# A change to a kernel

A Trainium2 kernel in raw Bass. Each change is traced through the code before it is run; then its result is given, and at the end why.

## The inputs

From the reference program:

~~~python
kernel_name = 'mk_flamingo_gated_d4_seqx_r8_9e8736'
~~~

The reference program's inputs, by name, type and shape:

~~~text
x: float32 [16, 64, 128]
ctx_1024: float32 [16, 64, 128]
itok_BxS_8_8191: int32 [16, 64]
itok_BxS2_1_8191: int32 [16, 64]
mask_BxSxS2_if1: int32 [16, 64, 64]
mask_BxS2_bk0: bool [16, 64]
g_xattn: float32 [4]
g_ffn: float32 [4]
L0_xattn_W: float32 [128, 256]
L0_xattn_b: float32 [128]
L0_ffn_Wq: float32 [128, 256]
L0_ffn_bq: float32 [256]
L0_ffn_bn_gamma: float32 [32]
L0_ffn_bn_beta: float32 [32]
L0_ffn_sub_key0: float32 [32, 16]
L0_ffn_sub_key1: float32 [32, 16]
L0_ffn_expert_down: float32 [128, 128]
L0_ffn_expert_up: float32 [128, 128]
L1_xattn_W_q: float32 [128, 128]
L1_xattn_W_k: float32 [128, 128]
L1_xattn_W_v: float32 [128, 128]
L1_xattn_W_o: float32 [128, 128]
L1_ffn_rW1: float32 [64, 128]
L1_ffn_rb1: float32 [64]
L1_ffn_ln_g: float32 [64]
L1_ffn_ln_b: float32 [64]
L1_ffn_rW2: float32 [8, 64]
L1_ffn_rb2: float32 [8]
L1_ffn_qW: float32 [8, 128, 128]
L1_ffn_qb: float32 [8, 128]
L1_ffn_kW: float32 [8, 128, 128]
L1_ffn_kb: float32 [8, 128]
L1_ffn_vW: float32 [8, 128, 128]
L1_ffn_vb: float32 [8, 128]
L1_ffn_oW: float32 [8, 128, 128]
L1_ffn_ob: float32 [8, 128]
L2_xattn_Wq: float32 [128, 128]
L2_xattn_Wk: float32 [128, 128]
L2_xattn_Wv: float32 [128, 128]
L2_xattn_Wo: float32 [128, 128]
L2_ffn_gate_w: float32 [16, 128]
L2_ffn_w1: float32 [16, 64, 128]
L2_ffn_w3: float32 [16, 64, 128]
L2_ffn_w2: float32 [16, 128, 64]
L2_ffn_sw1: float32 [64, 128]
L2_ffn_sw3: float32 [64, 128]
L2_ffn_sw2: float32 [128, 64]
L3_xattn_ln_x_g: float32 [128]
L3_xattn_ln_x_b: float32 [128]
L3_xattn_ln_l_g: float32 [128]
L3_xattn_ln_l_b: float32 [128]
L3_xattn_q_gamma: float32 [64]
L3_xattn_k_gamma: float32 [64]
L3_xattn_W_q: float32 [128, 128]
L3_xattn_W_kv: float32 [128, 256]
L3_xattn_W_out: float32 [128, 128]
L3_xattn_b_out: float32 [128]
L3_ffn_fast_b: float32 [16, 16]
L3_ffn_w_fc: float32 [512, 128]
L3_ffn_w_proj: float32 [128, 512]
L3_ffn_u: float32 [512, 16]
L3_ffn_v: float32 [16, 128]
L3_ffn_gate: float32 []
~~~

## The kernel

This version passes the check below. Parts that the changes do not touch are left out, as marked.

~~~python
from contextlib import ExitStack
import numpy as np
import concourse.bass as bass
from concourse import mybir
F32 = mybir.dt.float32
I32 = mybir.dt.int32
BF16 = mybir.dt.bfloat16
ACT = mybir.ActivationFunctionType
ALU = mybir.AluOpType
AX = mybir.AxisListType
P = 128
BATCH, SEQ, DIM = 16, 64, 128
TOKENS = BATCH * SEQ
TILES = TOKENS // P
HEADS, HEAD_DIM = 16, 8
HALF = 512
PK_HEADS, PK_KEYS, PK_TOP = 8, 32, 4
# ... lines 18 to 20 left out
AE, AE_HID = 8, 64
FE, FE_HID, FE_TOP = 16, 64, 4
PAIRS = FE // 2 + 1
L_HEADS, L_DIM = 2, 64
KEYS = 2 * SEQ
HIDDEN, RANK = 512, 16
CHUNKS = HIDDEN // P
# ... lines 28 to 53 left out
PACK_COLS = _at
GROUPS = ["rows", "pk_up", "head_rows", "e_ob", "e_o", "sink", "f_w2", "b_gate"]
def group_ends():
    return [OFFSET[name][0] + OFFSET[name][1] for name in GROUPS]
def build(nc, d_x, d_ctx, d_ctxt, d_pack, d_gates, d_qpos, d_kpos, d_mask, d_keep, d_out):
    ctx = ExitStack()
    with ctx:
        def sb(name, cols, dt=F32):
            return ctx.enter_context(nc.sbuf_tensor(name, [P, cols], dt))
        def sem(name):
            return ctx.enter_context(nc.semaphore(name))
        bank = [ctx.enter_context(nc.psum_tensor(f"bank{i}", [P, HALF], F32)) for i in range(8)]
        pack = sb("pack", PACK_COLS)
        def W(name, a=0, n=None, rows=P):
            at, width = OFFSET[name]
            return pack[0:rows, at + a:at + a + (width if n is None else n)]
# ... lines 70 to 74 left out
        SCR = sb("scratch", 16384)
# ... lines 76 to 78 left out
        PB = sb("probs", 2 * HEADS * SEQ)
        PTB = sb("probsT", 2 * HEADS * SEQ)
# ... lines 81 to 110 left out
        row_at = {"b0": 0, "b3": P, "rb1": 2 * P, "rb2": 3 * P}
        in_x = sem("in_x")
# ... lines 113 to 120 stand in the diff
        var_ready = sem("var_ready")
        std_ready = sem("std_ready")
# ... lines 123 to 136 left out
            def link(self, ins):
                self.mark(ins)
                self.settle()
# ... lines 140 to 143 left out
        def half_rstd_pool(g, n, j):
            half = slice(4 * j, 4 * j + 4)
            g.wait_ge(var_ready, 2 * n + j + 1)
            g.tensor_scalar(shifted[:, half], MV[:, half, 1], EPS, None, ALU.add).then_inc(own_pool, 1)
# ... lines 148 to 158 left out
        def turn_scalar(a, n, banks=(0, 1)):
            for j in range(2):
                a.wait_ge(turned, 2 * n + j + 1)
                a.copy(HT[:, HALF * j:HALF * j + HALF], bank[banks[j]][:, :]).then_inc(ht_ready, 1)
# ... lines 163 to 185 left out
        def l0x_vector(v, o):
# ... lines 187 to 193 left out
            for j in range(2):
# ... lines 195 to 197 left out
                if j == 0:
                    v.wait_ge(in_pack[1], 16)
# ... lines 200 to 210 left out
        def l0x_tensor(pe):
            pe.wait_ge(in_pack[0], 16)
# ... lines 213 to 237 left out
        second = SCR[:, 8448:8960].rearrange("p (b h k) -> p b h k", b=2, h=PK_HEADS)
# ... lines 239 to 256 left out
        p0n = PTB[:, 0:TILES * PK_HEADS * PK_FAR]
        p0nt = p0n[:, :].rearrange("p (t h i) -> p t h i", t=TILES, h=PK_HEADS)
        knorm = PTB[:, 512:512 + 2 * PK_KEYS]
        pk_q, pk_qa = sem("pk_q"), sem("pk_qa")
# ... lines 261 to 265 left out
        pk_eh, pk_gelu, pk_out, pk_pwread = sem("pk_eh"), sem("pk_gelu"), sem("pk_out"), sem("pk_pwread")
# ... lines 267 to 272 stand in the diff
        AHEAD = 2
        def l0f_ahead_vector(v, o):
# ... lines 275 to 277 left out
            for t in range(TILES):
                here = slice(SEQ * t, SEQ * t + SEQ)
                v.scalar_tensor_tensor(ND[:, here], kpos[:, here], qposf[:, t:t + 1], MADD[:, here],
                                       ALU.subtract, ALU.add)
# ... lines 282 to 284 left out
        def l0f_spread_keys_vector(v, o):
# ... lines 286 to 288 left out
            v.tensor_tensor(keybd.rearrange("p (h k) -> p h k", h=4), W("pk_keys").rearrange("p (h k) -> p h k", h=4),
                            knorm[:, None, :].to_broadcast(shape), ALU.mult).then_inc(pk_keys, 1)
        def l0f_vector(v, o):
# ... lines 292 to 298 left out
            for j in range(2):
                for a_ in range(2):
                    v.wait_ge(pk_q, 2 * j + a_ + 1)
                    v.bn_stats(st[:, 2 * a_ + j, :], bank[4 + 2 * a_ + j][:, :]).then_inc(pk_moments, 1)
# ... lines 303 to 309 left out
            v.tensor_tensor(agg[:, :, 1], agg[:, :, 1], msq, ALU.add).then_inc(pk_rowstat, 1)
# ... lines 311 to 316 left out
            v.tensor_scalar(pkst[:, 34:35], qvar, EPS, None, ALU.add).then_inc(pk_qvar, 1)
            v.wait_ge(pk_qrstd, 1)
            scale, shift = pkst[:, 36:37], pkst[:, 37:38]
# ... lines 320 to 323 left out
            for j in range(2):
                here = slice(HALF * j, HALF * j + HALF)
                for a_ in range(2):
                    v.wait_ge(pk_qa, 2 * j + a_ + 1)
# ... lines 328 to 342 left out
            for step in range(TILES + 4):
                t = step
                if t < TILES:
# ... lines 346 to 357 left out
                    v.tensor_tensor(sx[:, t % 2, TOPS:TOPS + NEARS].rearrange("p (h i) -> p h i", h=PK_HEADS),
                                    raw0[:, :, 0:PK_FAR], rn[:, PK_GROUPS * t:PK_GROUPS * (t + 1)].rearrange("p (h c) -> p h c", c=2)[:, :, 0:1]
                                    .to_broadcast([P, PK_HEADS, PK_FAR]), ALU.mult).then_inc(pk_sx, 1)
# ... lines 361 to 367 left out
                if 0 <= t < TILES:
# ... lines 369 to 386 left out
                    v.tensor_reduce(far[:, t, PK_KEYS - 1:PK_KEYS], rem, AX.X, ALU.add).then_inc(pk_far, 1)
                    v.wait_ge(pk_p0, t + 1)
                    v.wait_ge(pk_far, t + 1)
                t = step - 3
# ... lines 391 to 398 left out
                t = step - 4
                if 0 <= t < TILES:
                    peer_to_x(v, t)
                if step == TILES:
                    next_stats_vector(v, o, 0, range(4))
                elif step == TILES + 1:
                    next_shift_vector(v, 0)
                    next_stats_vector(v, o, 1, (4, 5))
                elif step == TILES + 2:
                    next_stats_vector(v, o, 1, (6,))
                elif step == TILES + 3:
                    next_stats_vector(v, o, 1, (7,))
# ... lines 411 to 434 left out
        def next_turn_scalar(a, j):
            a.wait_ge(turned, 4 + j + 1)
            a.copy(HT[:, HALF * j:HALF * j + HALF], bank[4][:, :]).then_inc(ht_ready, 1)
        def keys_ahead_tensor(pe):
            pe.wait_ge(in_pack[2], REST)
# ... lines 440 to 444 left out
        def keys_ahead_scalar(a):
            for i in range(AHEAD):
                a.wait_ge(a_keys, i + 1)
                a.copy(KT[:, P * i:P * i + P], bank[5 + i][:, 0:P]).then_inc(a_k, 1)
# ... lines 449 to 454 left out
        def peer_to_x(v, t):
# ... lines 456 to 458 left out
            v.scalar_tensor_tensor(Xt[:, t, :], bank[UP_BANK[t % 2]][:, 0:P], gate[:, 1:2], Xt[:, t, :],
                                   ALU.mult, ALU.add).then_inc(pk_x, 1)
        def l0f_tensor(pe):
            pe.wait_ge(in_pack[1], 16)
# ... lines 463 to 465 left out
            pe.matmul(bank[2][:, 0:2 * P], W("ones"), keysq, start=True, stop=True).then_inc(pk_keysum, 1)
            for j in range(2):
                for a_ in range(2):
                    pe.wait_ge(ht_ready, 2 * 1 + j + 1)
                    pe.matmul(bank[4 + 2 * a_ + j][:, :], W("pk_wq", P * a_, P), HT[:, HALF * j:HALF * j + HALF],
# ... lines 471 to 476 left out
            agg = pkst[:, 24:28].rearrange("p (a c) -> p a c", a=2)
# ... lines 478 to 483 stand in the diff
                        pe.wait_ge(pk_last_sq, 1)
                    else:
                        pe.wait_ge(pk_sq, 2 * j + a_ + 1)
                    at = 64 * j + 32 * a_
                    ins = pe.matmul(bank[3][at:at + 32, :], W("pk_group"), sq[:, a_, HALF * j:HALF * j + HALF],
# ... lines 489 to 491 left out
            pe.wait_ge(pk_qa, 4)
            pe.wait_ge(pk_keys, 3)
            def scores(t):
# ... lines 495 to 497 left out
                for a_ in range(2):
                    ins = pe.matmul(bank[SCORE_BANK[t % 3]][:, 2 * P * a_:2 * P * a_ + 2 * P],
                                    qn[:, a_, P * t:P * t + P], keybd, start=True, stop=True)
# ... lines 501 to 508 left out
            for c in range(4):
                pe.wait_ge(pk_n2, c // 2 + 1)
# ... lines 511 to 517 stand in the diff
                if t + 3 < TILES:
                    scores(t + 3)
# ... lines 520 to 536 left out
        def l0f_scalar(a):
            a.wait_ge(pk_keys, 2)
            a.activation(knorm, knorm, ACT.Sqrt).then_inc(pk_keyr, 1)
            a.wait_ge(in_pack[1], 16)
            for j in range(2):
                for a_ in range(2):
                    a.wait_ge(pk_moments, 2 * j + a_ + 1)
                    a.activation(qa[:, a_, HALF * j:HALF * j + HALF], bank[4 + 2 * a_ + j][:, :], ACT.Identity,
# ... lines 545 to 561 stand in the diff
                a.wait_ge(pk_sx, 2 * t + 2)
                if t >= 2:
# ... lines 564 to 568 left out
                for h in range(PK_HEADS):
                    at = PK_GROUPS * t + 2 * h + 1
                    ins = a.activation(ex1[:, t % 2, h, :], raw[:, h, 1, :], ACT.Exp, scale=rn[:, at:at + 1])
# ... lines 572 to 574 left out
                        a.wait_ge(pk_eh, j + 1)
                        a.activation(gelu_t[:, HALF * j:HALF * j + HALF], bank[j][:, :], ACT.Gelu).then_inc(pk_gelu, 1)
# ... lines 577 to 582 stand in the diff
                    g.wait_ge(pk_p0, t + 1)
                    g.wait_ge(pk_second, t + 1)
# ... lines 585 to 587 left out
                    g.tensor_tensor(pw[:, t % 2], p0nt[:, t][:, :, :, None].to_broadcast(shape),
                                    second[:, t % 2][:, :, None, :].to_broadcast(shape), ALU.mult).then_inc(pk_pw, 1)
                t = step
                if t < TILES:
                    g.wait_ge(pk_mask, t + 1)
                    g.wait_ge(pk_chosen, t + 1)
# ... lines 594 to 599 stand in the diff
                                               sem("a_x"))
        a_pt = [sem("a_pt0"), sem("a_pt1")]
        rope_q, rope_k = sem("rope_q"), sem("rope_k")
        lead_s, lead_t, lead_pv, lead_out = 2, 3, 4, 5
        class Attention:
            def __init__(self, first, gate_k, wq, wk, wv, wo, rope=False, biased=False, keys=None,
                         queries=None):
                self.first, self.n, self.gate_k = first, TILES, gate_k
                self.wq, self.wk, self.wv, self.wo = wq, wk, wv, wo
                self.rope, self.biased, self.keys, self.queries = rope, biased, keys, queries
        spread_keys = SCR[:, 0:8192].rearrange("p (u b h k) -> p u b h k", u=TILES, b=2, h=PAIRS_H)
        cross2_queries = SCR[:, 4096:5120]
# ... lines 612 to 617 left out
        def attend_tensor(pe, A):
            for s in range(A.n + lead_out + 1):
# ... lines 620 to 622 left out
                if 0 <= i < A.n:
# ... lines 624 to 636 left out
                    for b in range(2):
                        for half in range(2):
                            rows = slice(SEQ * half, SEQ * half + SEQ)
# ... lines 640 to 734 left out
        def attend_scalar(a, A):
            for s in range(FIRST_BATCH if A.biased else A.n + lead_t + 1):
                i = s - 1
                if 0 <= i < A.n:
# ... lines 739 to 741 left out
                    if not A.rope:
                        if i >= AHEAD:
                            a.copy(KT[:, q0:q0 + P], pj[:, 0:P]).then_inc(a_k, 1)
# ... lines 745 to 747 left out
                    for half in range(2):
                        rows = slice(SEQ * half, SEQ * half + SEQ)
# ... lines 750 to 755 left out
                if 0 <= i < A.n:
                    g = A.first + i
                    for half in range(2):
# ... lines 759 to 762 left out
                        a.copy(PTB[:, at:at + HALF], bank[PT_BANK[half]][:, :]).then_inc(a_pt[half], 1)
                i = s - lead_s
                if 0 <= i < A.n:
                    g = A.first + i
                    for half in range(2):
                        a.wait_ge(a_sub, 2 * g + half + 1)
                        at = 1024 * (g % 2) + HALF * half
                        a.activation(PB[:, at:at + HALF], PB[:, at:at + HALF], ACT.Exp).then_inc(a_exp, 1)
# ... lines 771 to 784 left out
        def attend_vector(v, o, A):
            for s in range(lead_s, A.n + lead_out + 2):
                i = s - lead_out - 1
                if 0 <= i < A.n:
                    g, t = A.first + i, i
                    v.wait_ge(a_out, g + 1)
                    v.scalar_tensor_tensor(Xt[:, t, :], bank[Y_BANK][:, 0:P], gate[:, A.gate_k:A.gate_k + 1],
                                           Xt[:, t, :], ALU.mult, ALU.add).then_inc(a_x, 1)
                i = s - lead_s
                if 0 <= i < A.n:
# ... lines 795 to 801 left out
                    for half, (probs, scores, m) in enumerate(parts):
# ... lines 803 to 809 left out
                        v.tensor_tensor(probs, scores, m[:, :, None].to_broadcast([P, 8, SEQ]),
                                        ALU.subtract).then_inc(a_sub, 1)
# ... lines 812 to 844 left out
        def attend_pool(gp, A):
            for i in range(A.n):
                g = A.first + i
                if A.rope:
# ... lines 849 to 851 left out
                    elif i == 2:
                        gp.wait_ge(normed, 4 * TILES)
                    elif i == 4:
                        rope_pool(gp, 3, cross2_queries, 1, rope_q, 5)
                        gp.wait_ge(m_pt, 2 * BATCH)
                    gp.wait_ge(rope_k, i // 4 + 1)
                else:
                    if i == 0:
                        gp.wait_ge(pk_score, TILES)
                    elif i == 2:
                        half_rstd_pool(gp, 2, 1)
                    elif i == 6:
                        gp.wait_ge(pk_out, TILES)
                    gp.wait_ge(a_k, g + 1)
                keys = KT[:, P * (g % RING_Q):P * (g % RING_Q) + P].rearrange("p (b k) -> p b k", b=2)
                shape = [P, 2, PAIRS_H, SEQ]
                gp.tensor_tensor(A.keys[:, i], keys[:, :, None, :].to_broadcast(shape),
                                 W("head_rows")[:, None, :, None].to_broadcast(shape), ALU.mult)\
                    .then_inc(a_kbd, 1)
                if A.biased and i == A.n - 2:
                    router_pool(gp, 7)
        def l1x_vector(v, o):
            attend_vector(v, o, cross1)
# ... lines 875 to 971 left out
        def router_scalar(a, s, place):
            for c, stage in place.get(s, ()):
                src, tiles = bank[stage_bank(c, stage)], router_tiles[c]
                n = len(tiles)
                if stage == 1:
                    a.wait_ge(r_turn, nth(c, 1, 1, 3))
                    a.copy(ht(tiles[0], n), src[:, 0:n * P]).then_inc(r_ht, 1)
                elif stage == 2:
                    a.wait_ge(r_h, nth(c, 2, 2, 4))
                    a.copy(r1[c], src[:, 0:n * AE_HID]).then_inc(r_hc, 1)
                elif stage == 3:
                    a.wait_ge(r_turn, nth(c, 3, 1, 3))
                    a.activation(r1t[c], src[0:AE_HID, 0:n * P], ACT.Relu, bias=W("r_b", rows=AE_HID),
                                 scale=W("r_g", rows=AE_HID)).then_inc(r_ht, 1)
                elif stage == 4:
                    a.wait_ge(r_h, nth(c, 4, 2, 4))
                    a.copy(choice(c, "lt"), src[:, 0:n * AE]).then_inc(r_hc, 1)
                elif stage in (5, 7):
# ... lines 990 to 994 left out
                    a.copy(pick_t[:, :, at:at + 2 * P], src[:, :].rearrange("p (s t) -> p s t", s=2)).then_inc(m_maskc, 1)
                else:
# ... lines 997 to 1001 left out
                    a.copy(GT[0:AE, at:at + 2 * P], src[0:AE, P:3 * P]).then_inc(r_ready, 1)
# ... lines 1003 to 1047 left out
        def router_pool(g, s):
            for c, stage in END.get(s, ()):
                if stage in (0, 2):
# ... lines 1051 to 1054 left out
                    g.tensor_scalar(shifted[:, here], MV[:, here, 1], EPS, None, ALU.add).then_inc(r_eps, 1)
# ... lines 1056 to 1097 left out
        QUARTER_PIECES = 2 * PAIRS_H + 4
# ... lines 1099 to 1102 left out
        def pieces_of(b):
            first = QUARTER_PIECES + 5 * b
# ... lines 1105 to 1203 left out
        def l1f_vector(v, o):
            for b in range(BATCH + 2):
# ... lines 1206 to 1242 left out
                if b >= 3 and b % 2 == 1:
                    t = b // 2 - 1
                    v.wait_ge(m_y, t + 1)
                    v.scalar_tensor_tensor(Xt[:, t, :], bank[7][:, 0:P], gate[:, 3:4], Xt[:, t, :],
                                           ALU.mult, ALU.add).then_inc(m_x, 1)
# ... lines 1248 to 1263 left out
        def out_bias_scalar(a):
            a.wait_ge(r_ob, 1)
            a.copy(OB[0:AE, :], bank[7][0:AE, 0:P]).then_inc(r_ob, 1)
        def l1f_tensor(pe):
            for b in range(BATCH + 2):
                todo = pieces_of(b)
                if b < BATCH:
# ... lines 1271 to 1281 left out
                    for h2 in range(PAIRS_H):
                        for hh in range(2):
                            rows = slice(SEQ * hh, SEQ * hh + SEQ)
# ... lines 1285 to 1317 left out
                if 1 <= b <= BATCH:
# ... lines 1319 to 1323 left out
                    for hh in range(2):
                        u = 2 * (b - 1) + hh
                        pe.wait_ge(m_ptc, u + 1)
                        for i in range(4):
                            for rh in range(2):
                                rows = slice(SEQ * rh, SEQ * rh + SEQ)
# ... lines 1330 to 1351 left out
        def l1f_scalar(a):
            for b in range(BATCH + 1):
                todo = pieces_of(b)
                if b == 0:
                    for u in range(2):
# ... lines 1357 to 1359 left out
                        a.activation(pair_p[u], pair_p[u], ACT.Exp, scale=SCALE8).then_inc(m_exp, 1)
# ... lines 1361 to 1365 left out
                for k in range(2):
                    if b >= 1:
# ... lines 1368 to 1371 left out
                        a.copy(pair_pt[u % 2], bank[2][:, :]).then_inc(m_ptc, 1)
                    if 1 <= b < BATCH:
                        u = 2 * b + k
                        a.wait_ge(m_sub, u + 1)
                        a.activation(pair_p[u % 4], pair_p[u % 4], ACT.Exp, scale=SCALE8).then_inc(m_exp, 1)
# ... lines 1377 to 1423 left out
        def half_power(g, j):
            half = slice(4 * j, 4 * j + 4)
            g.wait_ge(var_ready, 7 + j)
            g.tensor_scalar(shifted[:, half], MV[:, half, 1], EPS, None, ALU.add).then_inc(own_pool, 1)
# ... lines 1428 to 1439 left out
        def half_turned(a, j, k):
            a.wait_ge(turned, 7 + j)
            a.copy(HT[:, HALF * j:HALF * j + HALF], bank[k][:, :]).then_inc(ht_ready, 1)
# ... lines 1443 to 1473 left out
        def rope_pool(g, n, dst, j, ready, need):
            at = HALF * (n % 2)
            g.wait_ge(rp_b, need)
            g.tensor_tensor(dst[:, HALF * j:HALF * j + HALF], t_cos[:, at:at + HALF], t_sin[:, at:at + HALF], ALU.add)\
                .then_inc(ready, 1)
        f_logits, f_sub, f_exp, f_comb, f_ct, f_ctr = (sem("f_logits"), sem("f_sub"), sem("f_exp"), sem("f_comb"),
                                                       sem("f_ct"), sem("f_ctr"))
        f_h1, f_h3, f_crep, f_silu, f_gated, f_act = (sem("f_h1"), sem("f_h3"), sem("f_crep"), sem("f_silu"),
                                                      sem("f_gated"), sem("f_act"))
        f_down, f_x = sem("f_down"), sem("f_x")
        l_cat, l_q, l_qq, l_kk, l_sq, l_rn = (sem("l_cat"), sem("l_q"), sem("l_qq"), sem("l_kk"), sem("l_sq"),
                                              sem("l_rn"))
        l_kn, l_zero, l_qkn, l_turn, l_qkt, l_s = (sem("l_kn"), sem("l_zero"), sem("l_qkn"), sem("l_turn"),
                                                   sem("l_qkt"), sem("l_s"))
# ... lines 1488 to 1494 stand in the diff
        W1_BANK, W3_BANK, CREP_BANK, ACC_BANK = 0, (1, 2), 3, 4
# ... lines 1496 to 1502 left out
        comb = SCR[:, 11296:12320].rearrange("p (t e) -> p t e", t=TILES)
        flg, fle, fmk = SCR[:, 12832:12960], SCR[:, 12960:13088], SCR[:, 13088:13216]
        fm8, f_part = SCR[:, 13216:13280], SCR[:, 13280:13344].bitcast(BF16)
# ... lines 1506 to 1514 left out
        ptt = SCR[:, 11296:13344].rearrange("p (h t q) -> p h t q", h=L_HEADS, t=TILES)
        h2 = SCR[:, 13344:14368].rearrange("p (t d) -> p t d", t=TILES)
        h3 = SCR[:, 14368:15392].rearrange("p (t d) -> p t d", t=TILES)
# ... lines 1518 to 1525 left out
        on3 = KBD[:, 4608:5632]
# ... lines 1527 to 1538 stand in the diff
            return x[:, HALF * h:HALF * h + HALF]
        def x_half(h):
# ... lines 1541 to 1556 left out
        def four_power(g, c, twice=False):
# ... lines 1558 to 1562 left out
            else:
                g.tensor_scalar(shifted[:, here], MV[:, here, 1], EPS, None, ALU.add).then_inc(own_pool, 1)
# ... lines 1565 to 1583 left out
        def choose_four_vector(v, o, h):
# ... lines 1585 to 1595 left out
            v.tensor_tensor(et, lt, m8[:, :, 0:1].to_broadcast(shape), ALU.subtract).then_inc(f_sub, 1)
# ... lines 1597 to 1602 left out
            part = f_part[:, FOUR * FE * h:FOUR * FE * (h + 1)].rearrange("p (t e) -> p t e", t=FOUR)
# ... lines 1604 to 1609 left out
        def choose_four_scalar(a, h):
            mine = fle[:, FOUR * FE * h:FOUR * FE * (h + 1)]
            a.wait_ge(f_sub, h + 1)
# ... lines 1613 to 1624 left out
        def shares_scalar(a, h):
            a.wait_ge(f_ct, h + 1)
            a.copy(half_cols(comb_b, h), bank[5 + h][:, :]).then_inc(f_ctr, 1)
        def unit_tensor(pe, r):
# ... lines 1629 to 1635 left out
            if r == 1:
                pe.wait_ge(f_sub, 1)
# ... lines 1638 to 1641 left out
        def spread_tensor(pe, r):
# ... lines 1643 to 1647 left out
            if r >= 1:
                pe.wait_ge(f_act, (PAIRS - 1) * h + e)
            pe.matmul(bank[CREP_BANK][:, :], pick_three[:, P * e:P * e + P], half_cols(comb_b, h),
                      start=True, stop=True).then_inc(f_crep, 1)
        def down_tensor(pe, r):
# ... lines 1653 to 1655 left out
            else:
                pe.wait_ge(f_act, (PAIRS - 1) * h + e + 1)
            if r == PAIRS:
                pe.wait_ge(f_x, 1)
            for i in range(FOUR):
                ins = pe.matmul(bank[ACC_BANK][:, P * i:P * i + P], act_t[r % 3][:, P * i:P * i + P],
                                W("f_w2", P * e, P), start=(e == 0 and i == 0), stop=(e == PAIRS - 1 and i == FOUR - 1))
# ... lines 1663 to 1668 left out
        def gate_vector(v, r):
            v.wait_ge(f_silu, r + 1)
            v.wait_ge(f_h3, r + 1)
            shared = r % PAIRS == PAIRS - 1
            if shared and r >= 3:
                v.wait_ge(f_down, r - 2)
            v.tensor_tensor(act_t[r % 3] if shared else gated[r % 2], bank[W3_BANK[r % 2]][:, :], silu[r % 2], ALU.mult)\
                .then_inc(f_gated, 1)
        def share_vector(v, r):
            h, e = divmod(r, PAIRS)
            if e == PAIRS - 1:
# ... lines 1680 to 1683 left out
            v.wait_ge(f_crep, (PAIRS - 1) * h + e + 1)
            v.tensor_tensor(act_t[r % 3], bank[CREP_BANK][:, :], gated[r % 2], ALU.mult).then_inc(f_act, 1)
        def latent_mask_vector(v, o):
            o.link(v.memset(mask3, 0.0))
            v.tensor_copy(own_rows, W("own_rows", rows=2)).then_inc(l_mask, 1)
# ... lines 1689 to 1691 left out
        def latent_in_vector(v, o, h):
            v.wait_ge(f_down, PAIRS * (h + 1))
# ... lines 1694 to 1715 left out
        def latent_scale_vector(v, o, h):
# ... lines 1717 to 1720 left out
            v.tensor_tensor(x, x, rr[:, at:at + 8, None].to_broadcast([P, 8, L_DIM]), ALU.mult).then_inc(l_qkn, 1)
# ... lines 1722 to 1725 left out
        def latent_scores_vector(v, o, h):
            p3 = pp.rearrange("p (h t j) -> p h t j", h=L_HEADS, t=TILES)
            for head in range(L_HEADS):
# ... lines 1729 to 1732 left out
                v.tensor_tensor(p3[:, head, FOUR * h:FOUR * h + FOUR, :], s3, m[:, :, None].to_broadcast([P, FOUR, KEYS]),
                                ALU.subtract).then_inc(l_sub, 1)
        def latent_out_vector(v, o, h):
            for i in range(FOUR):
# ... lines 1737 to 1742 left out
                v.tensor_tensor(on3[:, P * t:P * t + P].rearrange("p (h d) -> p h d", h=L_HEADS), o3[:, :, 0:L_DIM],
                                r_[:, :, None].to_broadcast([P, L_HEADS, L_DIM]), ALU.mult).then_inc(l_on, 1)
# ... lines 1745 to 1749 left out
        def latent_project_tensor(pe, h, pairs):
# ... lines 1751 to 1757 stand in the diff
                                        cat_t[:, 2 * (FOUR * h + i) + b, SEQ:KEYS], W("l3_q"), start=True, stop=True)
# ... lines 1759 to 1832 left out
        def cat_scalar(a, c, k):
            h = c % 2
            latent = c >= L_NORM
            g_, b_ = (W("l_g"), W("l_b")) if latent else (W("x_g"), W("x_b"))
            at = SEQ if latent else 0
            a.wait_ge(turned, 9 + c)
            a.activation(cat_t[:, 8 * h:8 * h + 8, at:at + SEQ], bank[k][:, :].rearrange("p (b s) -> p b s", b=8),
                         ACT.Identity, bias=b_, scale=g_).then_inc(l_cat, 1)
        def latent_project_scalar(a, h, pairs):
            A, B, C = FREE_BANKS[h]
            if pairs[0] == 0:
                a.wait_ge(l_q, 5 * h + 1)
                a.copy(half_cols(qq, h), bank[B][:, :]).then_inc(l_qq, 1)
# ... lines 1846 to 1856 left out
        def latent_turn_scalar(a, h):
            A, B, C = FREE_BANKS[h]
            a.wait_ge(l_turn, 3 * h + 1)
            for head in range(L_HEADS):
                rows = slice(L_DIM * head, L_DIM * head + L_DIM)
# ... lines 1862 to 1871 left out
        def latent_probs_scalar(a, h):
            A, B, C = FREE_BANKS[h]
            for head, k in enumerate((A, B)):
                a.wait_ge(l_pt, 2 * h + head + 1)
                a.copy(ptt[:, head, FOUR * h:FOUR * h + FOUR, :].rearrange("p t q -> p (t q)"), bank[k][:, :])\
                    .then_inc(l_ptt, 1)
# ... lines 1878 to 1940 stand in the diff
                pe.wait_ge(b_w, 1)
                pe.wait_ge(l_x, h + 1)
            for c in chunks:
                if h == 1:
                    pe.wait_ge(b_relu, CHUNKS)
                elif c == 3:
                    pe.wait_ge(b_relu, 1)
                pe.matmul(bank[UP3_BANK[h][c]][:, :], weff[:, P * c:P * c + P], half_cols(HT, h), start=True, stop=True)\
                    .then_inc(b_h, 1)
        def up3_scalar(a, h, chunks):
            for c in chunks:
                n = CHUNKS * h + c
# ... lines 1953 to 1963 left out
        def down3_tensor(pe, h, chunks):
            for c in chunks:
                pe.wait_ge(b_r2, CHUNKS * h + c + 1)
                for i in range(FOUR):
                    ins = pe.matmul(bank[Y3_BANK[h]][:, P * i:P * i + P], r2[h][c][:, P * i:P * i + P],
                                    peff[:, P * c:P * c + P], start=(c == 0 and i == 0), stop=(c == CHUNKS - 1 and i == FOUR - 1))
                if c == CHUNKS - 1:
# ... lines 1971 to 1974 left out
        def tail_vector(v, o):
            v.wait_ge(a_x, 2 * TILES)
            four_stats(v, o, F_NORM + 1, x_half(1))
            for r in range(UNITS):
                gate_vector(v, r)
                if r == 0:
# ... lines 1981 to 1988 stand in the diff
                if r == 1:
# ... lines 1990 to 1994 left out
                elif r == 3:
                    for h in range(2):
# ... lines 1997 to 2004 stand in the diff
                    latent_squares_vector(v, o, 0, (2, 3))
# ... lines 2006 to 2030 left out
        def tail_tensor(pe):
            pe.wait_ge(a_sub, 4 * TILES)
            unit_tensor(pe, 0)
            for r in range(UNITS):
# ... lines 2035 to 2054 left out
                    shares_tensor(pe, 1)
                elif r == 4:
# ... lines 2057 to 2067 stand in the diff
            down_tensor(pe, UNITS - 1)
            latent_values_tensor(pe, 0)
# ... lines 2070 to 2090 left out
            pe.wait_ge(b_relu, CHUNKS)
# ... lines 2092 to 2095 left out
        def turned_scalar(a, c, h, k):
            a.wait_ge(turned, 9 + c)
            a.copy(half_cols(HT, h), bank[k][:, :]).then_inc(ht_ready, 1)
        def tail_scalar(a):
            choose_four_scalar(a, 0)
            unit_scalar(a, 0)
            for r in range(UNITS):
# ... lines 2103 to 2105 left out
                    unit_scalar(a, r + 1)
                if r == 0:
# ... lines 2108 to 2124 stand in the diff
                    latent_project_scalar(a, 0, (0, 1))
# ... lines 2126 to 2160 left out
        block = ctx.enter_context(nc.Block())
        @block.sync
# ... lines 2163 to 2169 stand in the diff
            sp.dma_start(gates_in[:, :], d_gates).then_inc(in_gates, 16)
            load_pack(1)
# ... lines 2172 to 2178 stand in the diff
                    sp.wait_ge(a_kbd, 2 * TILES)
                    sp.dma_start(keep, d_keep).then_inc(in_ctx, 16)
                    sp.dma_start(Ct, d_ctx.rearrange("(t p) d -> p t d", p=P)).then_inc(in_ctx, 16)
                    for j in range(2):
                        sp.wait_ge(final_x, j + 1)
                        sp.dma_start(d_out.rearrange("(t p) d -> p t d", p=P)[:, 4 * j:4 * j + 4],
                                     Xt[:, 4 * j:4 * j + 4]).then_inc(out_stored, 16)
                end_layer(sp, k)
            sp.wait_ge(out_stored, 32)
        @block.gpsimd
        def _(g):
            for k in LAYERS:
                if k == 0:
# ... lines 2192 to 2198 left out
                    g.wait_ge(in_pack[2], REST)
# ... lines 2200 to 2205 left out
        def _(a):
            for k in LAYERS:
                if k == 0:
                    a.wait_ge(in_gates, 16)
# ... lines 2210 to 2215 stand in the diff
                    next_normalise_scalar(a, 0)
                    next_turn_scalar(a, 0)
# ... lines 2218 to 2234 left out
        def _(v):
            o = Order(v, own_vector)
            for k in LAYERS:
                if k == 0:
                    l0x_vector(v, o)
                    l0f_vector(v, o)
                    v.wait_ge(in_pack[2], REST)
# ... lines 2242 to 2246 left out
def lay_out(i):
    f = {k: np.asarray(v) for k, v in i.items()}
    blocks = {}
    def put(name, a, rows=P):
# ... lines 2251 to 2261 left out
    rows = np.zeros((1, 5 * P), np.float32)
# ... lines 2263 to 2380 left out
~~~

## The check

Each version is built for the chip and then run in the instruction-level simulator with its race detector on. The run must end, and the outputs must be finite and agree with the reference within bounds. A version can fail by a data race, a semaphore race, a deadlock, NaN or inf, wrong values, a read of memory that it has not written, or a refusal by the build. The simulator fills memory that was never written with NaN and refuses most reads of bytes that still belong to an earlier tile.

## Change 1, to the kernel above

~~~diff
--- before.py
+++ after.py
@@ -113,8 +113,9 @@
         in_ctx = sem("in_ctx")
         in_gates = sem("in_gates")
         in_small = sem("in_small")
-        in_pack = [sem(f"in_pack_{g}") for g in ("first", "second", "rest")]
-        REST = 16 * (len(GROUPS) - 2)
+        in_pack = [sem(f"in_pack_{g}") for g in ("first", "second", "rest", "last")]
+        REST = 16 * (len(GROUPS) - 3)
+        PACK_SEM = (0, 1) + (2,) * (len(GROUPS) - 3) + (3,)
         layer_end = sem("layer_end")
         own_vector, own_pool = sem("own_vector"), sem("own_pool")
         gate_ready = sem("gate_ready")
@@ -267,6 +268,80 @@
         pk_n2t, pk_x, pk_second = sem("pk_n2t"), sem("pk_x"), sem("pk_second")
         pk_mask, pk_chosen, pk_last_sq = sem("pk_mask"), sem("pk_chosen"), sem("pk_last_sq")
         pk_moments = sem("pk_moments")
+        weff, peff = W("b_fc"), W("b_proj")
+        wabs, pabs = SCR[:, 11264:11776], SCR[:, 11776:12288]
+        t1, fast = SCR[0:RANK, 12288:12800], SCR[:, 12800:13312]
+        wsum, whalf, wneg = SCR[:, 13312:13824], SCR[:, 13824:14336], SCR[:, 14336:14848]
+        psum, phalf = SCR[:, 14848:14976], SCR[:, 14976:15104]
+        b_sum, b_kept, b_pool, b_w = sem("b_sum"), sem("b_kept"), sem("b_pool"), sem("b_w")
+        def weights_abs_scalar(a):
+            a.wait_ge(in_pack[3], 16)
+            a.activation(wabs, weff, ACT.Abs).then_inc(b_kept, 1)
+            a.activation(pabs, peff, ACT.Abs).then_inc(b_kept, 1)
+        def weights_sums_tensor(pe):
+            pe.wait_ge(pk_qa, 4)
+            pe.wait_ge(b_kept, 2)
+            pe.matmul(bank[6][:, :], W("ones"), wabs, start=True, stop=True).then_inc(b_sum, 1)
+            for c in range(CHUNKS):
+                ins = pe.matmul(bank[7][:, 0:P], W("ones"), pabs[:, P * c:P * c + P], start=(c == 0), stop=(c == 3))
+            ins.then_inc(b_sum, 1)
+            pe.matmul(bank[5][0:RANK, :], W("b_fb", rows=RANK), W("b_ut", rows=RANK), start=True, stop=True)\
+                .then_inc(b_sum, 1)
+        def weights_fast_tensor(pe):
+            pe.wait_ge(b_kept, 5)
+            pe.matmul(bank[7][:, :], W("b_v", rows=RANK), t1, start=True, stop=True).then_inc(b_sum, 1)
+        def weights_sums_scalar(a):
+            a.wait_ge(b_sum, 1)
+            a.copy(wsum, bank[6][:, :]).then_inc(b_kept, 1)
+            a.wait_ge(b_sum, 2)
+            a.copy(psum, bank[7][:, 0:P]).then_inc(b_kept, 1)
+        def weights_t1_scalar(a):
+            a.wait_ge(b_sum, 3)
+            a.copy(t1, bank[5][0:RANK, :]).then_inc(b_kept, 1)
+        def weights_fast_scalar(a):
+            a.wait_ge(b_sum, 4)
+            a.copy(fast, bank[7][:, :]).then_inc(b_kept, 1)
+        def by_chunk(x):
+            return x.rearrange("p (c d) -> p c d", c=CHUNKS)
+        def over_chunks(x):
+            return x[:, None, :].to_broadcast([P, CHUNKS, P])
+        def scale_pool(g, scale, half, n, done):
+            g.tensor_scalar(scale, scale, 1.0 / n, 1e-5, ALU.mult, ALU.max).then_inc(b_pool, 1)
+            g.wait_ge(b_pool, done + 1)
+            g.tensor_scalar(half, scale, -0.5, None, ALU.mult).then_inc(b_pool, 1)
+            g.wait_ge(b_pool, done + 2)
+        def below_pool(g, neg, w, half, scale, half_in, done):
+            g.tensor_tensor(neg, w, half_in, ALU.is_lt).then_inc(b_pool, 1)
+            g.wait_ge(b_pool, done + 1)
+            g.tensor_scalar(half, scale, 0.5, None, ALU.mult).then_inc(b_pool, 1)
+            g.wait_ge(b_pool, done + 2)
+        def step_pool(g, out, a_, b_, op, done):
+            g.tensor_tensor(out, a_, b_, op).then_inc(b_pool, 1)
+            g.wait_ge(b_pool, done + 1)
+        def weights_pool(g, step):
+            if step == -1:
+                g.wait_ge(b_kept, 3)
+                scale_pool(g, wsum, whalf, P, 0)
+                below_pool(g, wneg, weff, whalf, wsum, whalf, 2)
+                step_pool(g, weff, weff, whalf, ALU.is_gt, 4)
+                step_pool(g, weff, weff, wneg, ALU.subtract, 5)
+                step_pool(g, weff, weff, wsum, ALU.mult, 6)
+                g.wait_ge(b_kept, 4)
+                scale_pool(g, psum, phalf, HIDDEN, 7)
+            elif step == 1:
+                below_pool(g, by_chunk(wneg), by_chunk(peff), phalf, psum, over_chunks(phalf), 9)
+            elif step == 2:
+                step_pool(g, by_chunk(peff), by_chunk(peff), over_chunks(phalf), ALU.is_gt, 11)
+            elif step == 3:
+                step_pool(g, by_chunk(peff), by_chunk(peff), by_chunk(wneg), ALU.subtract, 12)
+            elif step == 4:
+                step_pool(g, by_chunk(peff), by_chunk(peff), over_chunks(psum), ALU.mult, 13)
+            elif step == 5:
+                g.wait_ge(b_kept, 6)
+                g.tensor_scalar(fast, fast, W("b_gate"), None, ALU.mult).then_inc(b_pool, 1)
+                g.wait_ge(b_pool, 15)
+            elif step == 6:
+                g.tensor_tensor(weff, weff, fast, ALU.add).then_inc(b_w, 1)
         nshift = rsum[:, 0:TILES]
         c1_shift, a_keys = sem("c1_shift"), sem("a_keys")
         a_k = sem("a_k")
@@ -478,6 +553,7 @@
             for a_ in range(2):
                 ins = pe.matmul(bank[2][:, 0:2], W("pk_mean"), agg[:, a_, :], start=(a_ == 0), stop=(a_ == 1))
             ins.then_inc(pk_stat, 1)
+            weights_sums_tensor(pe)
             for j in range(2):
                 for a_ in range(2):
                     if 2 * j + a_ == 3:
@@ -511,7 +587,9 @@
                 ins = pe.transpose(bank[2][:, P * c:P * c + P], n2[:, P * c:P * c + P], ident)
             ins.then_inc(pk_n2t, 1)
             for t in (1, 2):
+                pe.wait_ge(b_kept, 5)
                 scores(t)
+            weights_fast_tensor(pe)
             pe.wait_ge(pk_gelu, 2)
             pe.wait_ge(pk_rn, 2)
             for t in range(TILES):
@@ -545,17 +623,20 @@
                                  bias=W("pk_bq", a_, 1)).then_inc(pk_qa, 1)
             a.wait_ge(pk_qvar, 1)
             a.activation(pkst[:, 35:36], pkst[:, 34:35], ACT.Sqrt).then_inc(pk_qrstd, 1)
+            weights_sums_scalar(a)
             for i in range(3):
                 j, a_ = divmod(i, 2)
                 a.wait_ge(pk_qn, i + 1)
                 a.activation(sq[:, a_, HALF * j:HALF * j + HALF], qn[:, a_, HALF * j:HALF * j + HALF], ACT.Square)\
                     .then_inc(pk_sq, 1)
+            weights_t1_scalar(a)
             position_bias_scalar(a, range(2))
             a.wait_ge(pk_n2t, 1)
             for j in range(2):
                 src = bank[2][:, :].rearrange("p (c j a g) -> p j c a g", c=4, j=2, a=2)[:, j, :, :, 0:8]
                 a.activation(rn[:, 64 * j:64 * j + 64].rearrange("p (c a g) -> p c a g", c=4, a=2), src, ACT.Sqrt)\
                     .then_inc(pk_rn, 1)
+            weights_fast_scalar(a)
             a.wait_ge(pk_rn, 3)
             for t in range(TILES):
                 raw = bank[SCORE_BANK[t % 3]][:, :].rearrange("p (h c k) -> p h c k", h=PK_HEADS, c=2)
@@ -577,6 +658,7 @@
                 else:
                     position_bias_scalar(a, range(2 * t, 2 * t + 2))
         def l0f_pool(g):
+            weights_pool(g, -1)
             for step in range(TILES + 1):
                 t = step - 1
                 if 0 <= t < TILES:
@@ -594,6 +676,7 @@
                     if t >= 2:
                         g.wait_ge(pk_pw, t - 1)
                     g.tensor_tensor(second[:, t % 2], mk1[:, t % 2], ex1[:, t % 2], ALU.mult).then_inc(pk_second, 1)
+                weights_pool(g, step)
         a_proj, a_q, a_v = sem("a_proj"), sem("a_q"), sem("a_v")
         a_kbd, a_s, a_max, a_sub, a_exp = sem("a_kbd"), sem("a_s"), sem("a_max"), sem("a_sub"), sem("a_exp")
         a_t, a_pv, a_inv, a_ots, a_out, a_x = (sem("a_t"), sem("a_pv"), sem("a_inv"), sem("a_ots"), sem("a_out"),
@@ -1488,7 +1571,6 @@
         l_sub, l_exp, l_pt, l_ptt, l_o, l_on = (sem("l_sub"), sem("l_exp"), sem("l_pt"), sem("l_ptt"), sem("l_o"),
                                                 sem("l_on"))
         l_ot, l_ots, l_y, l_x, l_mask = sem("l_ot"), sem("l_ots"), sem("l_y"), sem("l_x"), sem("l_mask")
-        b_abs, b_sum, b_kept, b_w = sem("b_abs"), sem("b_sum"), sem("b_kept"), sem("b_w")
         b_h, b_relu, b_r2, b_y, final_x = sem("b_h"), sem("b_relu"), sem("b_r2"), sem("b_y"), sem("final_x")
         UNITS = 2 * PAIRS
         FOUR = TILES // 2
@@ -1527,12 +1609,6 @@
         ot3 = KBD[:, 5632:6656]
         max3 = KBD[:, 6656:6672]
         inv3 = KBD[:, 6672:6688]
-        weff, peff = W("b_fc"), W("b_proj")
-        wabs, pabs = PTB[:, 0:512], PTB[:, 512:1024]
-        t1 = PTB[0:RANK, 1024:1536]
-        fast = PTB[:, 1536:2048]
-        wsum, whalf, wneg = PB[:, 0:512], PB[:, 512:1024], PB[:, 1024:1536]
-        psum, phalf = PB[:, 1536:1664], PB[:, 1664:1792]
         rl = silu
         r2 = (act_t + gated[0:1], tuple(kk[:, HALF * c:HALF * (c + 1)] for c in range(CHUNKS)))
         def half_cols(x, h):
@@ -1751,7 +1827,7 @@
             A, B, C = FREE_BANKS[h]
             if pairs[0] == 0:
                 pe.wait_ge(l_cat, 3 + h)
-                pe.wait_ge(b_kept, 4)
+                pe.wait_ge(f_sub, 2)
                 for i in range(FOUR):
                     for b in range(2):
                         ins = pe.matmul(bank[B][SEQ * b:SEQ * b + SEQ, P * i:P * i + P],
@@ -1878,63 +1954,6 @@
         def latent_out_scalar(a, h):
             a.wait_ge(l_ot, h + 1)
             a.copy(half_cols(ot3, h), bank[FREE_BANKS[h][1]][:, :]).then_inc(l_ots, 1)
-        def ternary_front(v, o, w, scale, n, half, neg, spread):
-            o.link(v.tensor_scalar(scale, scale, 1.0 / n, 1e-5, ALU.mult, ALU.max))
-            o.link(v.tensor_scalar(half, scale, -0.5, None, ALU.mult))
-            o.link(v.tensor_tensor(neg, w, spread(half), ALU.is_lt))
-            o.link(v.tensor_scalar(half, scale, 0.5, None, ALU.mult))
-        def ternary_back(v, o, w, scale, half, neg, spread):
-            o.link(v.tensor_tensor(w, w, spread(half), ALU.is_gt))
-            o.link(v.tensor_tensor(w, w, neg, ALU.subtract))
-            o.link(v.tensor_tensor(w, w, spread(scale), ALU.mult))
-        def by_chunk(x):
-            return x.rearrange("p (c d) -> p c d", c=CHUNKS)
-        def as_is(x):
-            return x
-        def over_chunks(x):
-            return x[:, None, :].to_broadcast([P, CHUNKS, P])
-        def weights_vector(v, o, part):
-            if part == 0:
-                v.wait_ge(b_kept, 1)
-                ternary_front(v, o, weff, wsum, P, whalf, wneg, as_is)
-            elif part == 1:
-                ternary_back(v, o, weff, wsum, whalf, wneg, as_is)
-            elif part == 2:
-                v.wait_ge(b_kept, 3)
-                ternary_front(v, o, by_chunk(peff), psum, HIDDEN, phalf, by_chunk(wneg), over_chunks)
-            else:
-                ternary_back(v, o, by_chunk(peff), psum, phalf, by_chunk(wneg), over_chunks)
-                v.wait_ge(b_kept, 4)
-                v.scalar_tensor_tensor(weff, fast, W("b_gate"), weff, ALU.mult, ALU.add).then_inc(b_w, 1)
-        def weights_tensor(pe, part):
-            if part == 0:
-                pe.wait_ge(b_abs, 1)
-                pe.wait_ge(f_sub, 2)
-                pe.matmul(bank[7][:, :], W("ones"), wabs, start=True, stop=True).then_inc(b_sum, 1)
-            elif part == 1:
-                pe.wait_ge(l_cat, 1)
-                pe.matmul(bank[5][0:RANK, :], W("b_fb", rows=RANK), W("b_ut", rows=RANK), start=True, stop=True)\
-                    .then_inc(b_sum, 1)
-                pe.wait_ge(b_abs, 2)
-                pe.wait_ge(l_cat, 2)
-                for c in range(CHUNKS):
-                    ins = pe.matmul(bank[6][:, 0:P], W("ones"), pabs[:, P * c:P * c + P], start=(c == 0), stop=(c == 3))
-                ins.then_inc(b_sum, 1)
-            else:
-                pe.wait_ge(b_kept, 2)
-                pe.matmul(bank[7][:, :], W("b_v", rows=RANK), t1, start=True, stop=True).then_inc(b_sum, 1)
-        def weights_scalar(a, part):
-            if part == 0:
-                a.wait_ge(b_sum, 1)
-                a.copy(wsum, bank[7][:, :]).then_inc(b_kept, 1)
-            elif part == 1:
-                a.wait_ge(b_sum, 2)
-                a.copy(t1, bank[5][0:RANK, :]).then_inc(b_kept, 1)
-                a.wait_ge(b_sum, 3)
-                a.copy(psum, bank[6][:, 0:P]).then_inc(b_kept, 1)
-            else:
-                a.wait_ge(b_sum, 4)
-                a.copy(fast, bank[7][:, :]).then_inc(b_kept, 1)
         def up3_tensor(pe, h, chunks):
             if chunks[0] == 0:
                 pe.wait_ge(ht_ready, 11 + h)
@@ -1981,8 +2000,6 @@
                     four_normalise(v, F_NORM + 1, x_half(1), h_half(1))
                 elif r == 10:
                     four_normalise(v, L_NORM, x_half(0), latent_half(0))
-                elif r == 11:
-                    weights_vector(v, o, 3)
                 elif r == 12:
                     latent_squares_vector(v, o, 0, (0, 1))
                 share_vector(v, r)
@@ -1997,8 +2014,6 @@
                         four_normalise(v, C_NORM + h, ctx_half(h), ctx_norm_half(h))
                 elif r == 4:
                     latent_mask_vector(v, o)
-                elif 5 <= r <= 7:
-                    weights_vector(v, o, r - 5)
                 elif r == 9:
                     latent_in_vector(v, o, 0)
                 elif r == 12:
@@ -2057,11 +2072,8 @@
                     for h in range(2):
                         pe.wait_ge(f_ctr, h + 1)
                         four_turn(pe, C_NORM + h, ctx_norm_half(h), 5 + h)
-                    weights_tensor(pe, 0)
-                elif r in (5, 6):
-                    weights_tensor(pe, r - 4)
                 elif r == 10:
-                    pe.wait_ge(b_kept, 2)
+                    pe.wait_ge(l_cat, 2)
                     four_turn(pe, L_NORM, latent_half(0), 5)
                 elif r == 16:
                     latent_probs_tensor(pe, 0)
@@ -2108,17 +2120,11 @@
                     turned_scalar(a, F_NORM + 1, 1, 6)
                 elif r == 1:
                     choose_four_scalar(a, 1)
-                elif r == 2:
-                    a.activation(wabs, W("b_fc"), ACT.Abs).then_inc(b_abs, 1)
-                    a.activation(pabs, W("b_proj"), ACT.Abs).then_inc(b_abs, 1)
                 elif r == 3:
                     shares_scalar(a, 1)
                 elif r == 4:
                     for h in range(2):
                         cat_scalar(a, C_NORM + h, 5 + h)
-                    weights_scalar(a, 0)
-                elif r in (5, 6):
-                    weights_scalar(a, r - 4)
                 elif r == 10:
                     cat_scalar(a, L_NORM, FREE_BANKS[0][0])
                 elif r == 11:
@@ -2163,7 +2169,7 @@
         def _(sp):
             ends = [0] + group_ends()
             def load_pack(g):
-                sp.dma_start(pack[:, ends[g]:ends[g + 1]], d_pack[:, ends[g]:ends[g + 1]]).then_inc(in_pack[min(g, 2)], 16)
+                sp.dma_start(pack[:, ends[g]:ends[g + 1]], d_pack[:, ends[g]:ends[g + 1]]).then_inc(in_pack[PACK_SEM[g]], 16)
             sp.dma_start(Xt, d_x.rearrange("(t p) d -> p t d", p=P)).then_inc(in_x, 16)
             load_pack(0)
             sp.dma_start(CT[:, :], d_ctxt).then_inc(in_ctx, 16)
@@ -2172,7 +2178,8 @@
             sp.dma_start(qpos[:, :], d_qpos).then_inc(in_small, 16)
             sp.dma_start(kpos[:, :], d_kpos).then_inc(in_small, 16)
             sp.dma_start(mask[:, :], d_mask).then_inc(in_small, 16)
-            for g in range(2, len(GROUPS)):
+            load_pack(len(GROUPS) - 1)
+            for g in range(2, len(GROUPS) - 1):
                 load_pack(g)
             for k in LAYERS:
                 if k == 0:
@@ -2210,6 +2217,7 @@
                     a.activation(gate[:, :], gates_in[:, :], ACT.Tanh).then_inc(gate_ready, 1)
                     turn_scalar(a, 0)
                     turn_scalar(a, 1)
+                    weights_abs_scalar(a)
                     l0f_scalar(a)
                     a.wait_ge(in_pack[2], REST)
                     keys_ahead_scalar(a)
~~~

### Trace

1. Hunks in order.
   - Load semaphores: `in_pack` grows to four, `REST` is `16 * (len(GROUPS) - 3)`, and `PACK_SEM` is new.
   - Definitions: `weff`, `peff` and temporaries in SCR columns 11264 to 15104; semaphores `b_sum`, `b_kept`, `b_pool`, `b_w`; helpers for scalar, PE and Pool.
   - `l0f_tensor`: `weights_sums_tensor` (banks 5, 6, 7), a wait on `b_kept` 5 before scores 1 and 2, and `weights_fast_tensor` (bank 7).
   - `l0f_scalar`: three evacuations of those banks.
   - `l0f_pool`: `weights_pool` at -1 and after every step.
   - Tail: old definitions and the `weights_*` calls removed; `latent_project_tensor` waits `f_sub` 2 instead of `b_kept` 4; r == 10 waits `l_cat` 2 instead of `b_kept` 2.
   - Sync: the last pack group is loaded before groups 2 to 6. Scalar: `weights_abs_scalar` before `l0f_scalar`.

2. Load counts. GROUPS has 8 names, so `PACK_SEM` is (0,1,2,2,2,2,2,3), 8 entries. Groups 2 to 6 are five DMAs, 5*16 = 80, and `REST` = 16*5 = 80. The full total is awaited, so no partial count can let a wait through. The last group has its own semaphore and is awaited with 16. The ranges `range(2, 7)` plus `load_pack(7)` load each group once.

3. Who still sees the last group? Scalar waits `in_pack[3]` directly. PE reads `b_fb` and `b_ut` after `pe.wait_ge(b_kept, 2)`, and scalar incremented that after its own wait. Pool first waits `b_kept` 3. `W("b_gate")` is read after `b_kept` 6. Later users come behind these chains. `W("ones")` is already read in `l0f_tensor` for `keysq`, behind `in_pack[1]`. Every printed reader of this group is ordered after its DMA.

4. PE sums. Can banks 5, 6 and 7 still be in use? The query matmuls fill `bank[4 + 2*a_ + j]`, that is 4 to 7. Vector's `bn_stats` reads each and increments `pk_moments`. Scalar waits for that, reads the bank and increments `pk_qa`. `pe.wait_ge(pk_qa, 4)` therefore covers both readers of all four banks. The outputs are [P,512] in bank 6, [P,128] in bank 7 and [16,512] in bank 5, each within 2 KiB. The four chunk matmuls in bank 7 use start at c == 0 only, with no other open group there.

5. `b_kept` values, all from scalar in order: abs 1 and 2, wsum 3, psum 4, t1 5, fast 6. `b_sum` values, all from PE in order: bank 6 is 1, bank 7 is 2, bank 5 is 3, fast is 4. Scalar waits 1, 2, 3, 4 against exactly these. Each semaphore has one incrementing engine, so no wait is met by a foreign increment.

6. Does the front of `l0f` deadlock? PE issues `pk_stat`, then waits `pk_qa` 4 and `b_kept` 2. Scalar reaches both before it waits `pk_qvar`. Vector produces `pk_qvar` from `pk_stat`, already issued. Scalar then needs `b_sum` 2, which PE gives with no further wait. PE goes on to `pk_sq`; scalar's squares follow `weights_sums_scalar` and need only vector's `pk_qn`. t1 follows, giving `b_kept` 5, before scalar waits `pk_n2t`. PE's wait on `b_kept` 5 comes after `pk_n2t` is issued. Then `weights_fast_tensor` gives `b_sum` 4, which scalar waits after the two Sqrt activations. No cycle appears.

7. Score banks. Do scores 1 and 2 overwrite banks 5 and 6 too early? They wait `b_kept` 5, after all three evacuations. Does `scores(0)` touch 5, 6 or 7, or do scores 1 or 2 use bank 7? `SCORE_BANK` is in lines left out, so this stays unseen. The placing of the new wait fits a first score bank outside 5 to 7.

8. Bank 7 after fast. The matmul waits `b_kept` 5, so the psum copy (4) is done. A later PE write to bank 7 in the tile loop comes after `pe.wait_ge(pk_gelu, 2)`. The gelu activations stand inside scalar's tile loop, after `weights_fast_scalar`. The Trainium skill's vector/scalar queue description gives ScalarE strict FIFO, and a gelu increment follows the copy on that queue. That closes bank 7 against the tile loop.

9. Pool counts. `scale_pool` from 0: 1, 2. `below_pool` from 2: 3, 4. Three steps: 5, 6, 7. `scale_pool` from 7: 8, 9. Step 1: 10, 11. Steps 2, 3, 4: 12, 13, 14. Step 5: 15, and it waits 15. Each wait equals the value just reached. Trips run 0 to 8, so step 6 occurs and `b_w` reaches 1. The skill warns that consecutive Pool instructions are no barrier between Q7 cores; here each dependent pair has a `b_pool` wait.

10. Pool arithmetic. `wneg` = weff < -scale/2 uses `whalf` before it is rewritten to +scale/2, with the wait between. Then weff = (weff > half) - neg, times scale. This is the old `ternary_front` and `ternary_back` order. The divisors P and HIDDEN are kept. For peff, `wneg` is reused only after the weff subtraction was awaited at 6. The final form was fast*gate + weff in one vector operation; it is now a multiply, a wait and an add. The value is the same within rounding.

11. In-place hazards. Pool overwrites weff after `b_kept` 3, and scalar's Abs read is count 1. peff is overwritten at step 2, after its Abs read (2). `fast` is scaled after `b_kept` 6. `wabs` and `pabs` are read by PE and never rewritten here.

12. Operands. Every Pool operand is SBUF: pack or SCR. No PSUM is touched, which the skill forbids for Pool. `tensor_scalar` and `tensor_tensor` with broadcast views already run on Pool. Is a compare op on Pool refused? The Trainium skill does not say; the printed lines show no ground for a refusal.

13. SCR layout. wabs 11264 to 11776, pabs to 12288, t1 and its rows to 12800, fast to 13312, wsum to 13824, whalf to 14336, wneg to 14848, psum to 14976, phalf to 15104. No overlap among them, all below 16384. `second` is at 8448 to 8960 and `spread_keys` ends at 8192. `comb`, `flg`, `ptt`, `h2` and `h3`, among others, overlap, but are views of later layers. Other `l0f` buffers in lines 213 to 256 are left out, so an overlap there cannot be excluded.

14. Can layer-1 work overwrite these while Pool still reads? Pool performs step 6 before its trips 7 and 8, and the last tiles need `pk_second` and `pk_pw` from those trips. The cross attention's SCR keys are written by Pool itself, below 8192. The late DMA of `keep` and `Ct` waits `a_kbd` 16, from later Pool instructions.

15. Tail waits. r == 10 turns into bank 5; its last reader is now `cat_scalar(a, C_NORM + h, 5 + h)`, covered by `l_cat` 2, which also covers bank 6. `latent_project_tensor` replaces `b_kept` 4, which guarded bank 7's fast copy. With that gone, the earlier guard for bank 7 was the removed `pe.wait_ge(f_sub, 2)`, now placed there. `choose_four_vector` increments `f_sub` once per half, so 2 is reached.

16. `b_w`. PE waits `b_w` 1 in `up3_tensor`, then reads weff. peff's last write was awaited at 14 before `b_w`, so `down3_tensor` is covered. The removed vector waits on `b_kept` also ordered vector behind scalar, but `gate_vector` waits `f_silu` r+1 every unit. `b_abs` leaves along with all printed users; `as_is` too.

17. Weighing. No printed line gives a fault. The riskiest new access is the fast product in bank 7 inside the running layer, closed by `pe.wait_ge(b_kept, 5)` before it and `pe.wait_ge(pk_gelu, 2)` after it. The remaining doubt is the unseen SCR and score-bank layout. The forecast is a pass.

Verdict before the run: it passes the check (chance of passing: 82 in 100).

### Result

The version was refused by the build.

~~~text
AssertionError: tensor_tensor on nc.gpsimd: is_lt with in0 dt.float32, in1 dt.float32 and out dt.float32 has no Pool-engine datapath: with a floating-point out the Pool engine runs only pow, or add, subtract and mult on floating-point inputs (neuron-cc: NCC_IBIR766 "the Pool engine only supports pow/add/subtract/mult for float TensorTensor", or NCC_IXCG966 / NCC_IXCG083 when in0 is a 32- or 64-bit integer); use nc.vector.tensor_tensor
  line 2204, in _: l0f_pool(g)
  line 661, in l0f_pool: weights_pool(g, -1)
  line 325, in weights_pool: below_pool(g, wneg, weff, whalf, wsum, whalf, 2)
  line 314, in below_pool: g.tensor_tensor(neg, w, half_in, ALU.is_lt).then_inc(b_pool, 1)
~~~

## Trying a fix

The message says that `tensor_tensor` on `nc.gpsimd` with a float32 `out` runs only pow, add, subtract and mult; `is_lt` is refused. Change 1 moved the compares of `ternary_front` and `ternary_back` from Vector to Pool. The first one reached is `ALU.is_lt` in `below_pool`, called from `weights_pool(g, -1)` after `scale_pool` had been built. The same slip stands in the two `step_pool` calls with `ALU.is_gt`, for `weff` and `peff`, and in the `below_pool` call of step 1. A repair on Pool has to supply both comparisons without a float compare between tensors. Subtracting the threshold and comparing the difference with the immediate 0.0 in `tensor_scalar` gives the same truth value. That keeps the work on Pool, whereas moving it back to Vector would undo the change. Each added instruction shifts the `b_pool` counts.

~~~diff
--- before.py
+++ after.py
@@ -312,7 +312,14 @@
             g.wait_ge(b_pool, done + 2)
         def below_pool(g, neg, w, half, scale, half_in, done):
-            g.tensor_tensor(neg, w, half_in, ALU.is_lt).then_inc(b_pool, 1)
+            g.tensor_tensor(neg, w, half_in, ALU.subtract).then_inc(b_pool, 1)
             g.wait_ge(b_pool, done + 1)
+            g.tensor_scalar(neg, neg, 0.0, None, ALU.is_lt).then_inc(b_pool, 1)
+            g.wait_ge(b_pool, done + 2)
             g.tensor_scalar(half, scale, 0.5, None, ALU.mult).then_inc(b_pool, 1)
+            g.wait_ge(b_pool, done + 3)
+        def above_pool(g, w, half_in, done):
+            g.tensor_tensor(w, w, half_in, ALU.subtract).then_inc(b_pool, 1)
+            g.wait_ge(b_pool, done + 1)
+            g.tensor_scalar(w, w, 0.0, None, ALU.is_gt).then_inc(b_pool, 1)
             g.wait_ge(b_pool, done + 2)
         def step_pool(g, out, a_, b_, op, done):
@@ -324,21 +331,21 @@
                 scale_pool(g, wsum, whalf, P, 0)
                 below_pool(g, wneg, weff, whalf, wsum, whalf, 2)
-                step_pool(g, weff, weff, whalf, ALU.is_gt, 4)
-                step_pool(g, weff, weff, wneg, ALU.subtract, 5)
-                step_pool(g, weff, weff, wsum, ALU.mult, 6)
+                above_pool(g, weff, whalf, 5)
+                step_pool(g, weff, weff, wneg, ALU.subtract, 7)
+                step_pool(g, weff, weff, wsum, ALU.mult, 8)
                 g.wait_ge(b_kept, 4)
-                scale_pool(g, psum, phalf, HIDDEN, 7)
+                scale_pool(g, psum, phalf, HIDDEN, 9)
             elif step == 1:
-                below_pool(g, by_chunk(wneg), by_chunk(peff), phalf, psum, over_chunks(phalf), 9)
+                below_pool(g, by_chunk(wneg), by_chunk(peff), phalf, psum, over_chunks(phalf), 11)
             elif step == 2:
-                step_pool(g, by_chunk(peff), by_chunk(peff), over_chunks(phalf), ALU.is_gt, 11)
+                above_pool(g, by_chunk(peff), over_chunks(phalf), 14)
             elif step == 3:
-                step_pool(g, by_chunk(peff), by_chunk(peff), by_chunk(wneg), ALU.subtract, 12)
+                step_pool(g, by_chunk(peff), by_chunk(peff), by_chunk(wneg), ALU.subtract, 16)
             elif step == 4:
-                step_pool(g, by_chunk(peff), by_chunk(peff), over_chunks(psum), ALU.mult, 13)
+                step_pool(g, by_chunk(peff), by_chunk(peff), over_chunks(psum), ALU.mult, 17)
             elif step == 5:
                 g.wait_ge(b_kept, 6)
                 g.tensor_scalar(fast, fast, W("b_gate"), None, ALU.mult).then_inc(b_pool, 1)
-                g.wait_ge(b_pool, 15)
+                g.wait_ge(b_pool, 19)
             elif step == 6:
                 g.tensor_tensor(weff, weff, fast, ALU.add).then_inc(b_w, 1)
~~~

Every Pool `tensor_tensor` of the weights is now subtract, mult or add. The `b_pool` counts run 2, 5, 7, 8, 9, 11 before the first trip, then 14, 16, 17, 18 and 19, each awaited before its result is used. The compare sits in `tensor_scalar`, a form outside the message's wording, though a compare there is untried. The build stopped before any run, so a clash in the unseen SCR layout could still show. A pass is likelier than not. Chance of passing: 68 in 100.

The patched version failed with a data race.

~~~text
RaceCondition: Single-core race (core 0)
WRITE(ctxT) without proper synchronization with prior op READ(ctxT) which is DVE instruction #955, but this WRITE is only synchronized with DVE instructions through #954.
Prior Instruction I-6479 : DVE TensorTensor wait:S[f_crep]>=8 out=[dt.float32@VM_set+576:[[2560, 128], [1, 512]]] in=[dt.float32@bank3_set:[[512, 128], [1, 512]], dt.float32@ctxT_set+512:[[1024, 128], [1, 512]]] op=AluOpType.mult  update:S[f_act]++1
Current Instruction I-6486 : DVE TensorTensor wait:S[f_h3]>=10 out=[dt.float32@ctxT_set+512:[[1024, 128], [1, 512]]] in=[dt.float32@bank2_set:[[512, 128], [1, 512]], dt.float32@VM_set+1600:[[2560, 128], [1, 512]]] op=AluOpType.mult  update:S[f_gated]++1
~~~

### A second try, on top of the first

The refusal by the build is gone; a fault that it hid now shows. The message's `f_crep` 8 is `share_vector` at r == 7, which reads `gated[1]`. Its `f_h3` 10 is `gate_vector` at r == 9, which writes `gated[1]` again. Elsewhere the `f_crep` wait of unit r-1 covers this reuse, since `spread_tensor` waited for the `f_act` of r-2. But r == 8 is the shared unit and has no `f_crep` wait. The removed `weights_vector(v, o, 2)` stood behind `share_vector` at r == 7, and its `o.link` calls ordered the read. Trace step 16 trusted `f_silu`, which does not count that read. A repair can make unit 9 wait for unit 7's own `f_act`, count 8, which is `PAIRS - 1`; `gate_vector` is where the write stands.

~~~diff
--- before.py
+++ after.py
@@ -1756,4 +1756,6 @@
             if shared and r >= 3:
                 v.wait_ge(f_down, r - 2)
+            elif r == PAIRS:
+                v.wait_ge(f_act, PAIRS - 1)
             v.tensor_tensor(act_t[r % 3] if shared else gated[r % 2], bank[W3_BANK[r % 2]][:, :], silu[r % 2], ALU.mult)\
                 .then_inc(f_gated, 1)
~~~

Units 0 to 7 each increment `f_act` once on Vector, so the eighth increment is the read of `gated[1]` itself and lies before the wait in program order; nothing can deadlock, and later increments come behind the wait. Units 10 to 17 keep their `f_crep` cover. The detector stopped at its first race, so another order that rested on the removed links or on the moved buffers could follow in left-out lines. A pass is likelier than not. Chance of passing: 70 in 100.

The patched version passed the check.

The run confirms both repairs together: the subtract and immediate compare are accepted and agree with the reference, and no race is left in the check; the patched version was not run on a chip. The patch cures both faults and keeps the work on Pool, at four more Pool instructions. The second forecast's "Units 10 to 17 keep their `f_crep` cover" is false for 17: it is shared, writes `act_t[2]` and waits `f_down` 15.

## Why change 1 failed

The deciding rule comes from the build: on Pool, legality goes by instruction, ALU operation and dtypes together. An fp32 `tensor_tensor` comparison is outside it, while the `tensor_scalar` comparison with an immediate was accepted. Before the change, `ternary_front` and `ternary_back` issued every comparison on `v`, and Pool never met the rule.

The second fault has its own rule. In the check, program order on VectorE alone does not order a write after an earlier instruction's read of the same bytes; a wait on a semaphore that the reader, or a later VectorE compute instruction, increments, directly or through other engines, or an explicit drain, has to lie between them. `gate_vector` had such a path in every unit that reuses a `gated` buffer, except unit 9, since in the shared unit 8 before it `share_vector` waits for no `f_crep`. The removed `weights_vector` work closed that gap as a side effect, likely through `settle`, whose body is left out. The wait on `f_act` now states the dependency where the write stands.

On a chip. The build refuses this version, so no program exists and nothing reaches a chip.

The trace in hindsight. Step 12 went wrong. It asked "Is a compare op on Pool refused?" and closed with "the printed lines show no ground for a refusal". It took the absence of a printed rule for permission, and treated `tensor_scalar` and `tensor_tensor` on Pool as one capability whatever the ALU operation. The printed Pool `tensor_tensor` calls of the kernel before the change use only `ALU.mult` and `ALU.add`. The diff showed four comparisons new to that engine, and the doubt belonged in the final chance. Step 10 checked their arithmetic and order, not their legality.

Step 16 went wrong as well. It asked only how removing the vector work affected order behind scalar, and answered with `f_silu`. It did not ask what the removed `o.link` calls had ordered within VectorE, so the second write of `gated[1]` across the shared unit went unseen.

Step 1 counts three evacuations in `l0f_scalar`; the three calls added there make four copies. The counts of step 9 hold, and so does the strict FIFO in step 8. Step 17's "No printed line gives a fault" is false.

To carry over. When a change moves elementwise work from VectorE to Pool, check each ALU operation with its instruction and dtypes separately: an fp32 `tensor_tensor` comparison such as `is_lt` or `is_gt` is refused on Pool, while pow, add, subtract and mult are accepted. Then check what the removed instructions and their waits had ordered on the engine they left.
